# A change to a kernel

A Trainium2 kernel in raw Bass. Each change is traced through the code before it is run; then its result is given, and at the end why.

## The inputs

From the reference program:

~~~python
kernel_name = 'mk_vit_tower_postln_d1_tok_img2048_r4_3fd0f7'
~~~

The reference program's inputs, by name, type and shape:

~~~text
x: float32 [16, 256, 64, 2]
L0_tok_log_dt: float32 [256]
L0_tok_log_w_real: float32 [256, 64]
L0_tok_w_imag: float32 [256, 64]
L0_attn_ln_w: float32 [512]
L0_attn_ln_b: float32 [512]
L0_attn_W_in: float32 [512, 1536]
L0_attn_W_out: float32 [512, 512]
L0_ffn_w1: float32 [2048, 512]
L0_ffn_g1: float32 [512]
L0_ffn_w2: float32 [2048, 512]
L0_ffn_g2: float32 [512]
L0_ffn_w3: float32 [512, 2048]
L0_ffn_g3: float32 [2048]
~~~

## The kernel

This version passes the check below. Parts that the changes do not touch are left out, as marked.

~~~python
from contextlib import ExitStack
import numpy as np
import concourse.bass as bass
from concourse import mybir
F32 = mybir.dt.float32
F16 = mybir.dt.float16
I32 = mybir.dt.int32
ALU = mybir.AluOpType
ACT = mybir.ActivationFunctionType
AX = mybir.AxisListType
P = 128
B, S, D = 16, 256, 512
N = 64
HEADS, DH = 16, 32
HID = 2048
KD = D // P
LB = 8
LA = D // LB
# ... lines 19 to 57 left out
class Chain:
    def __init__(self, eng, sem, base=0):
        self.eng, self.sem, self.n, self.base = eng, sem, 0, base
    def did(self, ins):
        ins.then_inc(self.sem, 1)
        self.n += 1
        return self.n
    def link(self, ins):
        self.did(ins)
        self.eng.wait_ge(self.sem, self.base + self.n)
def s4d_phase(nc, ps, X, mats, io):
# ... lines 69 to 71 left out
    with ExitStack() as ctx:
        def sb(name, shape, dt=F32):
            return ctx.enter_context(nc.sbuf_tensor(name, shape, dt))
        def sem(name):
            return ctx.enter_context(nc.semaphore(name))
        ca = sb("ca", [P, S, B])
        cb = sb("cb", [P, S, B])
# ... lines 79 to 83 left out
        O = X[:].rearrange("p c t l -> p (c t l)").rearrange("p (c b g) -> p c b g", c=B, b=LB)
# ... lines 85 to 88 left out
        with ExitStack() as pre:
            def tmp(name, shape, dt=F32):
                return pre.enter_context(nc.sbuf_tensor(name, shape, dt))
# ... lines 92 to 107 left out
            with nc.Block() as block:
# ... lines 109 to 121 left out
                def _(pe):
                    pe.wait_ge(s_load, 8 * 16)
                    pe.wait_ge(s_dup, 1)
                    for q in range(2):
                        for hb in range(2):
                            src = wdup[:, q, hb].rearrange("p n r -> p (n r)")
                            ins = pe.transpose(ps[:, q, hb * P:(hb + 1) * P], src, mats[:, 0, :])
                    ins.then_inc(s_wT, 1)
                    for c4 in range(4):
                        pe.wait_ge(s_lc, 4 * 16)
                        for hb in range(2):
# ... lines 133 to 135 left out
                            for c in range(4):
                                ins = pe.transpose(ps[:, 2 + j % 4, c * P:(c + 1) * P], craw[:, 4 * c4 + c, hb, :], mats[:, 0, :])
                            ins.then_inc(s_pe, 1)
# ... lines 139 to 150 left out
                def _(act):
# ... lines 152 to 159 left out
                    for j in range(8):
                        act.wait_ge(s_pe, 9 + j)
                        act.copy(cb[:].rearrange("p h c -> p (h c)")[:, j * 512:(j + 1) * 512], ps[:, 2 + j % 4, :]).then_inc(s_ev, 1)
                    act.wait_ge(s_dve, SMALL_ANGLE)
                    act.activation(sm[3][:], sm[1][:], ACT.Sin).then_inc(s_act, 1)
                    act.activation(sm[4][:], sm[1][:], ACT.Sin, scale=0.5).then_inc(s_act, 1)
                    act.activation(sm[5][:], sm[2][:], ACT.Tanh, scale=0.5).then_inc(s_act, 1)
                    for s in range(3):
                        act.wait_ge(s_dve, TABLE0 + TABLE_OPS * s + 4)
                        act.activation(km[:], km[:], ACT.Sin, scale=-TWO_PI * (1 - 2.0 ** -22), bias=cols[:, 1:2]).then_inc(s_act, 1)
                        act.activation(dc[:], dc[:], ACT.Exp).then_inc(s_act, 1)
                        dsts = [[u2], [v1, v2], [ge1, ge2]][s]
                        first = [0, 1, 3][s]
                        for n, dst in enumerate(dsts):
                            for j in range(4):
                                act.wait_ge(s_pe, 17 + 4 * (first + n) + j)
                                act.copy(dst[:].rearrange("p h l -> p (h l)")[:, j * 512:(j + 1) * 512], ps[:, 2 + j, :]).then_inc(s_ev, 1)
                @block.vector
                def _(dve):
# ... lines 179 to 196 left out
                    th, ang, rho, sin_, half, tanh_, turn, cm1, e1, nr, ni, den, g1, g2 = [x[:] for x in sm]
# ... lines 198 to 251 left out
        with ExitStack() as mn:
            def tmp(name, shape, dt=F32):
                return mn.enter_context(nc.sbuf_tensor(name, shape, dt))
# ... lines 255 to 261 left out
            with nc.Block() as block:
                @block.vector
                def _(dve):
                    def step(i, k, warm):
                        h = bass.ds(i * HC, HC)
                        n = i + 1
                        if warm:
                            dve.wait_ge(s_mm, i - 1)
                        dve.tensor_tensor(rr[:, k].rearrange("p h (a c) -> p h a c", a=8), u1[:, h, :].unsqueeze(3).to_broadcast([P, HC, 8, 8]),
                                          v1[:, h, :].unsqueeze(2).to_broadcast([P, HC, 8, 8]), ALU.mult).then_inc(s_ra, 1)
                        dve.tensor_tensor(t1[:, k], ca[:, h, :].unsqueeze(3).to_broadcast([P, HC, B, LB]),
                                          ge1[:, h, :].unsqueeze(2).to_broadcast([P, HC, B, LB]), ALU.mult).then_inc(s_t1, 1)
                        dve.wait_ge(s_ra, n)
                        dve.wait_ge(s_rb, n)
                        dve.tensor_tensor(rr[:, k], rr[:, k], ra[:, k], ALU.add).then_inc(s_rr, 1)
# ... lines 277 to 282 left out
                def _(pool):
                    def step(i, k, warm):
                        h = bass.ds(i * HC, HC)
                        if warm:
                            pool.wait_ge(s_rr, i - 1)
                        pool.tensor_tensor(ra[:, k].rearrange("p h (a c) -> p h a c", a=8), u2[:, h, :].unsqueeze(3).to_broadcast([P, HC, 8, 8]),
                                           v2[:, h, :].unsqueeze(2).to_broadcast([P, HC, 8, 8]), ALU.mult).then_inc(s_rb, 1)
                        if warm:
                            pool.wait_ge(s_mm, i - 1)
                        pool.tensor_tensor(t2[:, k], cb[:, h, :].unsqueeze(3).to_broadcast([P, HC, B, LB]),
                                           ge2[:, h, :].unsqueeze(2).to_broadcast([P, HC, B, LB]), ALU.mult).then_inc(s_t2, 1)
# ... lines 294 to 299 left out
                def _(pe):
                    def step(i, k, warm):
                        if warm:
                            pe.wait_ge(s_out, i - 1)
                        pe.wait_ge(s_rr, i + 1)
                        pe.wait_ge(s_t1, i + 1)
                        pe.wait_ge(s_t2, i + 1)
                        for h in range(HC):
                            half = slice(LA * (h % 2), LA * (h % 2) + LA)
                            out = ps[half, k, (h // 2) * P:(h // 2) * P + P]
                            pe.matmul(out, rr[:, k, h, :], t1[:, k, h].rearrange("p c b -> p (c b)"), start=True, stop=False, skip_group_check=True)
                            ins = pe.matmul(out, rr[:, k, h, :], t2[:, k, h].rearrange("p c b -> p (c b)"), start=False, stop=True, skip_group_check=True)
                        ins.then_inc(s_mm, 1)
# ... lines 313 to 318 left out
                    for c in range(B):
                        for q in range(2):
# ... lines 321 to 323 left out
                            for b in range(4):
                                ins = pe.transpose(ps[:, bank, b * P:(b + 1) * P], O[:, c, 4 * q + b, :], mats[:, 0, :])
                            ins.then_inc(s_tp, 1)
                @block.scalar
                def _(act):
                    def step(i, k):
                        act.wait_ge(s_mm, i + 1)
                        act.copy(O[:, :, :, bass.ds(i * (HC // 2), HC // 2)].rearrange("p c b g -> p g c b"),
                                 ps[:, k, :].rearrange("p (g c b) -> p g c b", g=HC // 2, c=B)).then_inc(s_out, 1)
# ... lines 333 to 346 left out
def attention_weights(nc, ps, io, wi_hi, wi_lo, wo_hi, wo_lo, bias, unq, uno):
    with ExitStack() as ctx:
        def sb(name, shape, dt=F32):
            return ctx.enter_context(nc.sbuf_tensor(name, shape, dt))
        def sem(name):
            return ctx.enter_context(nc.semaphore(name))
# ... lines 353 to 369 left out
        with nc.Block() as block:
# ... lines 371 to 378 left out
            def _(pe):
                pe.wait_ge(w_bias_cols, KD)
                for n in range(3):
                    for k in range(KD):
                        ins = pe.matmul(ps[:, n, :], lnb_b[:, k, :], wi[:, k, n * D:(n + 1) * D], start=(k == 0), stop=(k == KD - 1))
                ins.then_inc(w_bias_done, 1)
# ... lines 385 to 397 left out
            def _(dve):
# ... lines 399 to 412 left out
                dve.tensor_reduce(mx[:, 0:1], aw[:], AX.X, ALU.max, apply_absolute_value=True).then_inc(w_max, 1)
# ... lines 414 to 433 left out
def attention_phase(nc, ps, X, mats, io):
    SCALE = 1.0 / float(np.sqrt(DH))
    ROT = DH // 2
    KM = 96
    with ExitStack() as ctx:
        def sb(name, shape, dt=F32):
            return ctx.enter_context(nc.sbuf_tensor(name, shape, dt))
        def sem(name):
            return ctx.enter_context(nc.semaphore(name))
        wi_hi, wi_lo = sb("wi_hi", [P, KD, 3 * D], F16), sb("wi_lo", [P, KD, 3 * D], F16)
        wo_hi, wo_lo = sb("wo_hi", [P, KD, D], F16), sb("wo_lo", [P, KD, D], F16)
        bias = sb("qkv_bias", [P, 3, D])
        unq, uno = sb("unq", [P, 1]), sb("uno", [P, 1])
        attention_weights(nc, ps, io, wi_hi, wi_lo, wo_hi, wo_lo, bias, unq[:], uno[:])
        rope = sb("rope", [P, 3, 2, ROT // 2])
        ident16 = sb("ident16", [P, P], F16)
        ones = sb("ones", [P, DH])
        held = sb("held", [P, 2])
        half = sb("minus_half", [P, 2])
        xh = sb("xh", [P, 2, D])
        xT_hi, xT_lo = sb("xT_hi", [P, KD, S], F16), sb("xT_lo", [P, KD, S], F16)
# ... lines 455 to 457 left out
        qs = sb("qs", [P, 2, HEADS, 3, DH], F16)
        ks = sb("ks", [P, 2, HEADS, 3, DH], F16)
        QT, KT = sb("QT", [P, HEADS, S], F16), sb("KT", [P, HEADS, S], F16)
        mneg = sb("mneg", [P, 2, HEADS], F16)
        mrow = sb("mrow", [P, S], F16)
# ... lines 463 to 465 left out
        CT_hi, CT_lo = sb("CT_hi", [P, 4, S], F16), sb("CT_lo", [P, 4, S], F16)
# ... lines 467 to 479 left out
        def uses(cur, nxt, nn, prev):
# ... lines 481 to 486 left out
            if nn:
                order += [("X", 0), ("X", 1)]
            return {u: n for n, u in enumerate(order)}
        PER = len(uses(True, True, True, True))
        class Ring:
            def __init__(self, c, cur, nxt, nn, prev):
                self.at = uses(cur, nxt, nn, prev)
                if isinstance(c, int):
                    before = {-1: 2, 0: PER, B - 2: PER * (B - 2) + PER - 2, B - 1: PER * (B - 1) + PER - 4, B: PER * (B - 1) + PER - 2}[c]
                    self.base = before // 2
# ... lines 497 to 504 left out
        def bank16(bank):
            return ps[:, bank, :].bitcast(F16)
        def run(eng, it):
            it(-1, False, True, True, False)
            it(0, True, True, True, False)
            with eng.Fori(1, B - 2) as c:
                it(c, True, True, True, True)
            it(B - 2, True, True, False, True)
            it(B - 1, True, False, False, True)
            it(B, False, False, False, True)
        with nc.Block() as block:
# ... lines 516 to 521 left out
            def _(pool):
                pool.memset(ones[:], 1.0).then_inc(a_set, 1)
                pool.memset(half[:], -0.5).then_inc(a_set, 1)
                pool.wait_ge(a_set, 2)
                pool.wait_ge(a_stat, 6)
                pool.tensor_tensor(rs1[:], ve1[:], half[:], ALU.pow).then_inc(a_pow1, 1)
                def it(c, cur, nxt, nn, prev):
# ... lines 529 to 538 left out
                    if prev:
                        pool.wait_ge(a_stat2, 6 * c)
                        pool.tensor_tensor(rs2[:], ve2[:], half[:], ALU.pow).then_inc(a_pow2, 1)
# ... lines 542 to 546 left out
                    if nn:
                        pool.wait_ge(a_stat, 6 * (c + 3))
                        pool.tensor_tensor(rs1[:], ve1[:], half[:], ALU.pow).then_inc(a_pow1, 1)
# ... lines 550 to 552 left out
                run(pool, it)
            @block.tensor
            def _(pe):
                pe.wait_ge(a_const, 3 * 16)
                pe.wait_ge(a_set, 2)
                def transpose_x(r, b):
                    for t in range(2):
                        bank, s, n = r.of("X", t)
                        if not (isinstance(n, int) and n == 0):
                            pe.wait_ge(ring_free[s], n)
                        pe.wait_ge(a_xh, 2 * b + t + 1)
                        for k in range(KD):
                            ins = pe.transpose(ps[:, bank, k * P:(k + 1) * P], xh[:, t, k * P:(k + 1) * P], mats[:, 0, :])
                        ins.then_inc(ring_full[s], 1)
                def three(out, lhs, rhs):
                    (ah, al), (bh, bl) = lhs, rhs
                    for k in range(KD):
                        pe.matmul(out, ah(k), bh(k), start=(k == 0), stop=False)
                        pe.matmul(out, ah(k), bl(k), start=False, stop=False)
                    for k in range(KD):
                        ins = pe.matmul(out, al(k), bh(k), start=False, stop=(k == KD - 1))
                    return ins
# ... lines 575 to 581 left out
                def it(c, cur, nxt, nn, prev):
# ... lines 583 to 595 left out
                    for j in range(8):
                        if cur:
# ... lines 598 to 602 left out
                            for h in range(4):
                                hh = 4 * (j // 2) + h
                                ins = pe.matmul(ps[:, 2 * (j % 2) + h // 2, (h % 2) * S:(h % 2) * S + S],
                                                QT[0:KM, hh, q0:q0 + P], KT[0:KM, hh, :], start=True, stop=True)
                            ins.then_inc(a_max, 1)
# ... lines 608 to 611 left out
                    if cur:
# ... lines 613 to 615 left out
                        mbank = bank16(CTX0 + 1)
                        for t in range(2):
                            ins = pe.transpose(mbank[KM:KM + HEADS, t * P:(t + 1) * P], mneg[:, t, :], ident16[:])
                        ins.then_inc(a_mT, 1)
                    if nxt:
                        project(r, ("E", 3), 1, 1)
                    def context(g):
# ... lines 623 to 630 left out
                        for part in range(2):
                            for kt in range(2):
                                for h in range(4):
                                    hh = 4 * g + h
                                    lhs = V[:, kt, hh * DH:(hh + 1) * DH] if part == 0 else ones[:]
                                    ins = pe.matmul(ps[32 * h:32 * h + 32, bank, part * S:(part + 1) * S], lhs,
                                                    PT[:, (hh // 2) % 4, hh % 2, kt, :], start=(kt == 0), stop=(kt == 1),
                                                    skip_group_check=True)
                        ins.then_inc(a_pv, 1)
                    def scores(y):
                        if y >= 2:
                            pe.wait_ge(a_exp, 8 * c + y - 1)
                        for h in range(2):
                            for kt in range(2):
                                hh = 2 * y + h
                                ins = pe.matmul(ps[:, 2 * (y % 2) + h, kt * S:(kt + 1) * S], KT[0:KM + HEADS, hh, kt * P:(kt + 1) * P],
                                                QT[0:KM + HEADS, hh, :], start=True, stop=True)
                        ins.then_inc(a_st, 1)
                    def stacks(i):
# ... lines 650 to 656 left out
                        for h in range(8):
                            hh = 8 * (i % 2) + h
                            ins = pe.transpose(bank16(bank)[0:KM, h * P:(h + 1) * P], src[:, t, hh].rearrange("p s d -> p (s d)"), ident16[:])
                        ins.then_inc(ring_full[s], 1)
# ... lines 661 to 687 left out
                run(pe, it)
            @block.scalar
            def _(act):
                def x_hi(r, b):
                    for t in range(2):
                        bank, s, n = r.of("X", t)
                        act.wait_ge(ring_full[s], n + 1)
                        act.copy(xT_hi[:, :, t * P:(t + 1) * P], ps[:, bank, :].rearrange("p (k q) -> p k q", k=KD)).then_inc(a_xhi, 1)
                def it(c, cur, nxt, nn, prev):
                    r = Ring(c, cur, nxt, nn, prev)
                    def high(t):
                        act.wait_ge(a_rope, 8 * (c + 1) + 4 * t + 4)
                        for q, (dst, first, second) in enumerate(((qs, 0, 2), (ks, 0, 1))):
                            act.copy(dst[:, t, :, first, :], qk[:, t, q, :].rearrange("p (h d) -> p h d", h=HEADS)).then_inc(a_hi, 1)
                        for q, (dst, first, second) in enumerate(((qs, 0, 2), (ks, 0, 1))):
                            act.copy(dst[:, t, :, second, :], qk[:, t, q, :].rearrange("p (h d) -> p h d", h=HEADS)).then_inc(a_dup, 1)
                    def exps(g):
                        for pr in range(2):
# ... lines 706 to 709 left out
                            act.activation(PT[:, y % 4].rearrange("p h k q -> p h (k q)"), ps[:, PAIRS[pr], :], ACT.Exp,
                                           scale=SCALE).then_inc(a_exp, 1)
# ... lines 712 to 714 left out
                    def stack_out(i):
                        bank, s, m = r.of("T", i)
                        act.wait_ge(ring_full[s], m + 1)
                        t, half = i // 4, 8 * (i % 2)
                        dst = QT if i % 4 < 2 else KT
                        act.copy(dst[0:KM, half:half + 8, t * P:(t + 1) * P],
                                 bank16(bank)[0:KM, :].rearrange("p (h q) -> p h q", h=8)).then_inc(ring_free[s], 1)
# ... lines 722 to 750 left out
                run(act, it)
            @block.vector
            def _(dve):
                tt, ts, stt = dve.tensor_tensor, dve.tensor_scalar, dve.scalar_tensor_tensor
                def normalise(b):
                    n = 6 * b
                    if not isinstance(b, int) or b:
                        dve.wait_ge(a_xh, 2 * b)
                    for t in range(2):
                        dve.bn_stats(st1[:, t, :], X[:, b, t, :]).then_inc(a_stat, 1)
# ... lines 761 to 766 left out
                def normalised(b):
# ... lines 768 to 770 left out
                    for t in range(2):
                        ts(xh[:, t, :], X[:, b, t, :], mv1[:, t, 0:1], rx1[:, t:t + 1], ALU.subtract, ALU.mult).then_inc(a_xh, 1)
                def x_lo(r, b):
                    for t in range(2):
                        bank, s, n = r.of("X", t)
                        dve.wait_ge(a_xhi, 2 * b + 1 + t)
                        tt(xT_lo[:, :, t * P:(t + 1) * P], ps[:, bank, :].rearrange("p (k q) -> p k q", k=KD),
                           xT_hi[:, :, t * P:(t + 1) * P], ALU.subtract).then_inc(ring_free[s], 1)
                def it(c, cur, nxt, nn, prev):
                    r = Ring(c, cur, nxt, nn, prev)
                    def row_max(j):
                        dve.wait_ge(a_max, 8 * c + j + 1)
                        dve.tensor_reduce(mneg[:, j % 2, 4 * (j // 2):4 * (j // 2) + 4],
                                          ps[:, PAIRS[j % 2], :].rearrange("p b (h k) -> p (b h) k", h=2), AX.X, ALU.max,
                                          negate=True).then_inc(a_red, 1)
                    def qk_out(j):
                        bank, s, m = r.of("E", j)
                        dve.wait_ge(ring_full[s], m + 1)
                        stt(out=qk[:, j // 2, j % 2, :], in0=ps[:, bank, :], scalar=unq[:, 0:1], in1=bias[:, j % 2, :],
# ... lines 790 to 814 left out
                    def residual(t):
                        bank, s, m = r.of("O", t)
                        dve.wait_ge(ring_full[s], m + 1)
                        stt(out=z[:, t, :], in0=ps[:, bank, :], scalar=uno[:, 0:1], in1=X[:, c - 1, t, :], op0=ALU.mult, op1=ALU.add).then_inc(ring_free[s], 1)
                        dve.wait_ge(ring_free[s], m + 1)
                        dve.bn_stats(st2[:, t, :], z[:, t, :]).then_inc(a_stat2, 1)
# ... lines 821 to 828 left out
                    for j in range(8):
                        if cur:
                            row_max(j)
                        if prev and j == 1:
                            residual(0)
                        if nxt and j in (3, 5):
                            qk_out(j // 2 - 1)
                    if cur:
                        dve.wait_ge(a_mT, c + 1)
                        dve.tensor_copy(mrow[KM:KM + HEADS, :], bank16(CTX0 + 1)[KM:KM + HEADS, 0:S]).then_inc(a_m1, 1)
# ... lines 839 to 844 left out
                    if prev:
                        residual(1)
# ... lines 847 to 862 left out
                    if nxt:
                        for t in range(2):
                            bank, s, m = r.of("V", t)
                            dve.wait_ge(ring_full[s], m + 1)
                            stt(out=V[:, t, :], in0=ps[:, bank, :], scalar=2.0 ** -16, in1=bias[:, 2, :], op0=ALU.mult, op1=ALU.add).then_inc(ring_free[s], 1)
                    if nn:
                        x_lo(r, c + 2)
                def second_norm(b):
                    dve.wait_ge(a_pow2, b + 1)
                    for t in range(2):
                        ts(X[:, b, t, :], z[:, t, :], mv2[:, t, 0:1], rs2[:, t:t + 1], ALU.subtract, ALU.mult).then_inc(a_h, 1)
# ... lines 874 to 877 left out
                run(dve, it)
def ffn_weight_phase(nc, ps, mats, io, w1T, w2T, w3T, atanh):
    PIECE, PIECES = 1024, HID * D // P // 1024
    HALVINGS = 3
    with ExitStack() as ctx:
        def sb(name, shape, dt=F32):
            return ctx.enter_context(nc.sbuf_tensor(name, shape, dt))
        def sem(name):
            return ctx.enter_context(nc.semaphore(name))
        raw = sb("w_raw", [P, 2, PIECES * PIECE])
        tern = sb("w_tern", [P, PIECES * PIECE], F16)
        ident16 = sb("w_ident16", [P, P], F16)
# ... lines 890 to 898 left out
        def bank16(bank):
            return ps[:, bank, :].bitcast(F16)
        def out_of(w, i):
            if w < 2:
                return (w1T, w2T)[w][:, i % KD, (i // KD) * 1024:(i // KD + 1) * 1024]
            return w3T[:, 2 * i:2 * i + 2, :].rearrange("p k o -> p (k o)")
        with nc.Block() as block:
# ... lines 906 to 917 left out
            def _(pe):
                pe.wait_ge(g_ones, 1)
                pe.wait_ge(g_id, 16)
                for w in range(3):
                    pe.wait_ge(g_sum, w + 1)
                    pe.matmul(ps[:, 0, w:w + 1], ones[:], rs[:, w:w + 1], start=True, stop=True).then_inc(g_tot, 1)
                    for i in range(8):
                        pe.wait_ge(g_tern, PIECES * w + (PIECES if w == 2 else PIECES // 2 * (i // KD + 1)))
# ... lines 926 to 928 left out
                        for b in range(8):
                            if w < 2:
                                at = (8 * (i // KD) + b) * D + (i % KD) * P
                            else:
                                at = (b % 4) * HID + (2 * i + b // 4) * P
                            ins = pe.transpose(bank16(2 + n % 4)[:, b * P:(b + 1) * P], tern[:, at:at + P], ident16[:])
                        ins.then_inc(g_T, 1)
            @block.scalar
            def _(act):
                for w in range(3):
                    act.wait_ge(g_inv, w + 1)
                    for i in range(PIECES):
                        cols = slice(i * PIECE, (i + 1) * PIECE)
                        act.activation(raw[:, w % 2, cols], raw[:, w % 2, cols], ACT.Tanh, scale=inv[:, w:w + 1]).then_inc(g_tanh, 1)
                    for i in range(1, 8, 2):
                        act.wait_ge(g_T, 8 * w + i + 1)
                        act.copy(out_of(w, i), bank16(2 + i % 4)[:, :]).then_inc(g_Ta, 1)
# ... lines 946 to 949 left out
            def _(dve):
# ... lines 951 to 953 left out
                def total(w):
                    dve.wait_ge(g_load[w], 16)
                    L(dve.tensor_reduce(part[:], raw[:, w % 2, :].rearrange("p (a b) -> p a b", a=16), AX.X, ALU.add, apply_absolute_value=True))
                    dve.tensor_reduce(rs[:, w:w + 1], part[:], AX.X, ALU.add).then_inc(g_sum, 1)
# ... lines 958 to 961 left out
                for w in range(3):
# ... lines 963 to 969 left out
                    for i in range(0, 8, 2):
                        dve.wait_ge(g_T, 8 * w + i + 1)
                        dve.tensor_copy(out_of(w, i), bank16(2 + i % 4)[:, :]).then_inc(g_Tv, 1)
# ... lines 973 to 987 left out
                    L(stt(out=a[4][:], in0=a[4][:], scalar=1.0 / k, in1=a[3][:], op0=ALU.add, op1=ALU.mult))
                L(stt(out=atanh, in0=a[4][:], scalar=1.0, in1=s, op0=ALU.add, op1=ALU.mult))
                L(ts(atanh, atanh, 2.0 ** HALVINGS, None, ALU.mult))
def ffn_phase(nc, ps, X, io, w1T, w2T, w3T, atanh, out):
    ROUND = MAGIC + 0x6600
    OFFSET = 1536.0
    RMS_EPS = 1e-8
    CHUNKS = HID // 512
    with ExitStack() as ctx:
        def sb(name, shape, dt=F32):
            return ctx.enter_context(nc.sbuf_tensor(name, shape, dt))
        def sem(name):
            return ctx.enter_context(nc.semaphore(name))
        g12 = sb("g12", [P, 2, D])
        g3 = sb("g3", [P, HID])
        at127 = sb("at127", [P, 3])
        half, held = sb("f_halfb", [P, 1]), sb("f_held", [P, 1])
        off = sb("f_off", [P, 2])
# ... lines 1006 to 1012 stand in the diff
        v = sb("f_vv", [P, HID])
        u3 = sb("f_u3b", [P, HID])
        q3 = sb("f_q3b", [P, HID])
        low, low3 = q[:].bitcast(F16).rearrange("p i (d w) -> p i d w", w=2)[:, :, :, 0], q3[:].bitcast(F16).rearrange("p (d w) -> p d w", w=2)[:, :, 0]
        q3T = sb("f_q3Tb", [P, HID // P, P], F16)
        z = sb("f_zb", [P, D])
        amax = sb("f_amaxb", [P, 2])
        ssum, msq, rms = sb("f_ssum", [P, 1]), sb("f_msq", [P, 1]), sb("f_rms", [P, 1])
        top, topr = sb("f_top", [P, 2]), sb("f_topr", [P, 2])
        s12 = sb("f_s12", [P, 2])
        d12 = sb("f_d12", [P, 2, 2])
        ss3, am3 = sb("f_ss3", [P, CHUNKS]), sb("f_am3b", [P, CHUNKS])
        t3 = [sb(f"f_t3{i}", [P, 1]) for i in range(8)]
        rms3 = sb("f_rms3", [P, 1])
        s3 = sb("f_s3b", [P, 1])
        d3 = sb("f_d3b", [P, 2])
        st, mv, ve, rz = sb("f_stb", [P, 6]), sb("f_mv", [P, 2]), sb("f_ve", [P, 1]), sb("f_rz", [P, 1])
        names = ("f_const f_set f_half f_u f_am f_ssq f_pow f_sc f_q f_qT f_qTo f_a f_b f_silu f_v f_sq f_u3 f_am3 f_s3 f_pow3 "
                 "f_q3 f_q3T f_q3oa f_q3ov f_y f_z f_st f_powz f_h f_out").split()
        K = {n: sem(n + "_s") for n in names}
# ... lines 1033 to 1048 stand in the diff
                sp.dma_start(ident16[:], io["c_ident16"]).then_inc(K["f_const"], 16)
                for i, name in enumerate(("L0_ffn_g1", "L0_ffn_g2")):
                    sp.dma_start(g12[:, i, :], io[name].rearrange("(o d) -> o d", o=1).broadcast_to([P, D])).then_inc(K["f_const"], 16)
                sp.dma_start(g3[:], io["L0_ffn_g3"].rearrange("(o d) -> o d", o=1).broadcast_to([P, HID])).then_inc(K["f_const"], 16)
                def store(c):
                    sp.wait_ge(K["f_h"], 2 * (c + 1))
                    sp.dma_start(out[c].rearrange("(p t) d -> p t d", t=2), X[:, c]).then_inc(K["f_out"], 16)
                with sp.Fori(0, B) as c:
                    store(c)
                sp.wait_ge(K["f_out"], 16 * B)
            @block.gpsimd
            def _(pool):
# ... lines 1061 to 1108 stand in the diff
                            pe.wait_ge(K[("f_q3oa", "f_q3ov")[b]], T)
                        for k in range(8):
# ... lines 1111 to 1117 stand in the diff
                        if k % 8 == 0:
# ... lines 1119 to 1125 stand in the diff
                        for i, (wT, full, free) in enumerate(((w1T, "f_a", "f_silu"), (w2T, "f_b", "f_v"))):
# ... lines 1127 to 1146 stand in the diff
                def sum_squares(c, t, T):
                    if not (isinstance(T, int) and T == 0):
                        act.wait_ge(K["f_ssq"], T)
                    act.activation(sqx[:], X[:, c, t, :], ACT.Square, accum_out=ssum[:]).then_inc(K["f_ssq"], 1)
                def quantise(T):
# ... lines 1152 to 1160 stand in the diff
                def square(T, j):
                    act.wait_ge(K["f_v"], CHUNKS * T + j + 1)
# ... lines 1163 to 1199 stand in the diff
                tt, ts, stt = dve.tensor_tensor, dve.tensor_scalar, dve.scalar_tensor_tensor
                ts(at127[:], atanh, 1.0 / 127, None, ALU.mult).then_inc(K["f_set"], 1)
                def front_a(c, t, T):
                    dve.wait_ge(K["f_u"], 2 * T + 2)
                    dve.tensor_reduce(amax[:], u[:], AX.X, ALU.max, apply_absolute_value=True).then_inc(K["f_am"], 1)
                    dve.wait_ge(K["f_ssq"], T + 1)
                    ts(msq[:], ssum[:], 1.0 / D, RMS_EPS, ALU.mult, ALU.add).then_inc(K["f_sc"], 1)
                def front_b(c, t, T):
                    n = SC * T
                    dve.wait_ge(K["f_am"], T + 1)
                    dve.wait_ge(K["f_pow"], T + 1)
                    ts(top[:], amax[:], rms[:], 1e-4, ALU.mult, ALU.max).then_inc(K["f_sc"], 1)
                    dve.wait_ge(K["f_sc"], n + 2)
# ... lines 1213 to 1218 stand in the diff
                    dve.tensor_reduce(am3[:, j:j + 1], u3[:, 512 * j:512 * j + 512], AX.X, ALU.max, apply_absolute_value=True).then_inc(K["f_am3"], 1)
                def finish(c, t, T):
                    dve.wait_ge(K["f_powz"], T + 1)
                    ts(X[:, c, t, :], z[:], mv[:, 0:1], rz[:], ALU.subtract, ALU.mult).then_inc(K["f_h"], 1)
                    dve.wait_ge(K["f_h"], T + 1)
                def residual(c, t, T):
                    n = ST * T
                    dve.wait_ge(K["f_y"], T + 1)
                    stt(out=z[:], in0=ps[:, 6, :], scalar=d3[:, t:t + 1], in1=X[:, c, t, :], op0=ALU.mult, op1=ALU.add).then_inc(K["f_z"], 1)
                    dve.wait_ge(K["f_z"], T + 1)
                    dve.bn_stats(st[:], z[:]).then_inc(K["f_st"], 1)
                    dve.wait_ge(K["f_st"], n + 1)
                    dve.memset(held[:], 0.0).then_inc(K["f_st"], 1)
                    dve.bn_aggr(mv[:], st[:]).then_inc(K["f_st"], 1)
                    dve.wait_ge(K["f_st"], n + 3)
                    ts(ve[:], mv[:, 1:2], LN_EPS, None, ALU.add).then_inc(K["f_st"], 1)
# ... lines 1235 to 1262 stand in the diff
                        ins.then_inc(K["f_s3"], 1)
                        if wait:
                            dve.wait_ge(K["f_s3"], n + k)
                    dve.wait_ge(K["f_sq"], CHUNKS * T + 4)
# ... lines 1267 to 1277 stand in the diff
                    step(7, ts(x[6], x[5], 1e-4, None, ALU.max))
                    step(8, dve.reciprocal(x[7], x[6]))
# ... lines 1280 to 1295 stand in the diff
                finish(B - 1, 1, 2 * B - 1)
def program(nc, io, out):
    with ExitStack() as ctx:
        X = ctx.enter_context(nc.sbuf_tensor("X", [P, B, 2, D], F32))
        mats = ctx.enter_context(nc.sbuf_tensor("mats", [P, 5, P], F32))
        ps = ctx.enter_context(nc.psum_tensor("ps", [P, 8, 512], F32))
        s4d_phase(nc, ps, X, mats, io)
        attention_phase(nc, ps, X, mats, io)
        w1T = ctx.enter_context(nc.sbuf_tensor("w1T", [P, KD, HID], F16))
        w2T = ctx.enter_context(nc.sbuf_tensor("w2T", [P, KD, HID], F16))
        w3T = ctx.enter_context(nc.sbuf_tensor("w3T", [P, HID // P, D], F16))
        atanh = ctx.enter_context(nc.sbuf_tensor("atanh", [P, 3], F32))
        ffn_weight_phase(nc, ps, mats, io, w1T, w2T, w3T, atanh[:])
        ffn_phase(nc, ps, X, io, w1T, w2T, w3T, atanh[:], out)
_INS = ["x", "L0_tok_log_dt", "L0_tok_log_w_real", "L0_tok_w_imag", "L0_attn_ln_w", "L0_attn_ln_b", "L0_attn_W_in",
        "L0_attn_W_out", "L0_ffn_w1", "L0_ffn_g1", "L0_ffn_w2", "L0_ffn_g2", "L0_ffn_w3", "L0_ffn_g3"]
def kernel(**inputs):
    import concourse.bacc as bacc
    from concourse.bass_utils import run_bass_kernel_spmd
    nc = bacc.Bacc("TRN2", target_bir_lowering=False, num_devices=1)
    arrays = {name: np.ascontiguousarray(inputs[name]) for name in _INS}
    arrays.update(shape_constants())
    io = {name: nc.dram_tensor(name, a.shape, mybir.dt.from_np(a.dtype), kind="ExternalInput").ap() for name, a in arrays.items()}
    out = nc.dram_tensor("out", (B, S, D), F32, kind="ExternalOutput").ap()
# ... lines 1320 to 1322 left out
~~~

## The check

Each version is built for the chip and then run in the instruction-level simulator with its race detector on. The run must end, and the outputs must be finite and agree with the reference within bounds. A version can fail by a data race, a semaphore race, a deadlock, NaN or inf, wrong values, a read of memory that it has not written, or a refusal by the build. The simulator fills memory that was never written with NaN and refuses most reads of bytes that still belong to an earlier tile. The race detector takes semaphore waits and drains, with what follows from them, as order. Queue order serves between TensorE's matmuls and transposes, except in the row-tile case below; on another engine it does not order a compute instruction's write after an earlier compute instruction's read, whatever the distance. It also counts as data races, when nothing orders them, two engines on one PSUM bank and 32-partition quadrant, reads included; two matmuls from different row tiles of one tiling mode into one bank and quadrant; and two Pool instructions in which different Q7 cores both read or both write the same 16 partitions, the cores being counted from each operand's start partition. A wait on an engine's compute instruction covers its earlier compute instructions. Most reads of SBUF or PSUM bytes last written under another tensor's name are refused, padding included.

## Change 1, to the kernel above

~~~diff
--- before.py
+++ after.py
@@ -1006,7 +1006,7 @@
         ident16 = sb("f_ident16", [P, P], F16)
         u = sb("f_u", [P, 2, D])
         q = sb("f_qq", [P, 2, D])
-        qT = sb("f_qT", [P, 2, KD, P], F16)
+        qT = sb("f_qT", [P, 2, 2, KD, P], F16)
         sqx = sb("f_sqx", [P, D])
         sq = sb("f_sqo", [P, 2, 512])
         gate = sb("f_gate", [P, 2, 512])
@@ -1033,16 +1033,16 @@
         SC, S3, ST = 5, 10, 4
         def bank16(bank):
             return ps[:, bank, :].bitcast(F16)
-        def run(eng, tile):
-            tile(0, 0, False, True, True, False)
-            tile(0, 1, True, True, True, False)
-            with eng.Fori(1, B - 1) as c:
-                tile(c, 0, True, True, True, True)
-                tile(c, 1, True, True, True, True)
-            tile(B - 1, 0, True, False, True, True)
-            tile(B - 1, 1, True, False, False, True)
-        def before(c, t):
-            return (c, 0) if t else (c - 1, 1)
+        def run(tile):
+            def all_tiles(eng):
+                tile(0, 0, 0, True, True)
+                tile(0, 1, 1, True, True)
+                with eng.Fori(1, B - 1) as c:
+                    tile(c, 0, 2, True, True)
+                    tile(c, 1, 2, True, True)
+                tile(B - 1, 0, 2, False, True)
+                tile(B - 1, 1, 2, False, False)
+            return all_tiles
         with nc.Block() as block:
             @block.sync
             def _(sp):
@@ -1061,48 +1061,53 @@
                 pool.memset(half[:], -0.5).then_inc(K["f_half"], 1)
                 pool.wait_ge(K["f_half"], 1)
                 pool.wait_ge(K["f_const"], 4 * 16)
-                def gains(c, t, T, first):
-                    if not first:
+                def gains(c, t, T):
+                    if not (isinstance(T, int) and T == 0):
                         pool.wait_ge(K["f_q"], 2 * T)
                     for i in range(2):
                         pool.tensor_tensor(u[:, i, :], X[:, c, t, :], g12[:, i, :], ALU.mult).then_inc(K["f_u"], 1)
                 def power_front(T):
                     pool.wait_ge(K["f_sc"], SC * T + 1)
                     pool.tensor_tensor(rms[:], msq[:], half[:], ALU.pow).then_inc(K["f_pow"], 1)
-                def tile(c, t, back, front, ahead, both):
+                def power_last(T):
+                    pool.wait_ge(K["f_st"], ST * T + 4)
+                    pool.tensor_tensor(rz[:], ve[:], half[:], ALU.pow).then_inc(K["f_powz"], 1)
+                def tile(c, t, back, front, ahead):
                     T = 2 * c + t
-                    for j in range(CHUNKS):
+                    def gain3(j):
                         pool.wait_ge(K["f_v"], CHUNKS * T + j + 1)
                         cols = slice(512 * j, 512 * j + 512)
                         pool.tensor_tensor(u3[:, cols], v[:, cols], g3[:, cols], ALU.mult).then_inc(K["f_u3"], 1)
                     if front:
-                        gains(c + 1, t, T + 2, False)
-                    pool.wait_ge(K["f_s3"], S3 * T + 4)
-                    pool.tensor_tensor(rms3[:], t3[2][:], half[:], ALU.pow).then_inc(K["f_pow3"], 1)
+                        gains(c + 1, t, T + 2)
+                    if back:
+                        pool.wait_ge(K["f_q3"], T)
+                    gain3(0)
+                    if back == 2:
+                        power_last(T - 2)
+                    gain3(1)
                     if front:
                         power_front(T + 2)
-                    if back:
-                        power_last(T - 1)
-                def power_last(T):
-                    pool.wait_ge(K["f_st"], ST * T + 4)
-                    pool.tensor_tensor(rz[:], ve[:], half[:], ALU.pow).then_inc(K["f_powz"], 1)
+                    gain3(2)
+                    gain3(3)
+                    pool.wait_ge(K["f_s3"], S3 * T + 3)
+                    pool.tensor_tensor(rms3[:], t3[2][:], half[:], ALU.pow).then_inc(K["f_pow3"], 1)
                 for T in range(2):
-                    gains(0, T, T, T == 0)
+                    gains(0, T, T)
                     power_front(T)
-                run(pool, tile)
+                run(tile)(pool)
+                power_last(2 * B - 2)
                 power_last(2 * B - 1)
             @block.tensor
             def _(pe):
                 pe.wait_ge(K["f_const"], 4 * 16)
-                def inputs(T, first):
+                def inputs(T):
                     pe.wait_ge(K["f_q"], 2 * T + 2)
-                    if not first:
-                        pe.wait_ge(K["f_qTo"], T)
                     for i in range(2):
                         for k in range(KD):
                             ins = pe.transpose(bank16(7)[:, (KD * i + k) * P:(KD * i + k + 1) * P], low[:, i, k * P:(k + 1) * P], ident16[:])
                     ins.then_inc(K["f_qT"], 1)
-                def last_product(T, c, t, fill):
+                def hidden(T):
                     pe.wait_ge(K["f_q3"], T + 1)
                     for b in range(2):
                         if not (isinstance(T, int) and T == 0):
@@ -1111,7 +1116,7 @@
                             kk = 8 * b + k
                             ins = pe.transpose(bank16(4 + b)[:, k * P:(k + 1) * P], low3[:, kk * P:(kk + 1) * P], ident16[:])
                         ins.then_inc(K["f_q3T"], 1)
-                    fill()
+                def last_product(T):
                     if not (isinstance(T, int) and T == 0):
                         pe.wait_ge(K["f_z"], T)
                     for k in range(HID // P):
@@ -1119,7 +1124,7 @@
                             pe.wait_ge(K[("f_q3oa", "f_q3ov")[k // 8]], T + 1)
                         ins = pe.matmul(ps[:, 6, :], q3T[:, k, :], w3T[:, k, :], start=(k == 0), stop=(k == HID // P - 1))
                     ins.then_inc(K["f_y"], 1)
-                def tile(c, t, back, front, ahead, both):
+                def tile(c, t, back, front, ahead):
                     T = 2 * c + t
                     pe.wait_ge(K["f_qTo"], T + 1)
                     for j in range(CHUNKS):
@@ -1127,20 +1132,19 @@
                             if not (isinstance(T, int) and T == 0 and j < 2):
                                 pe.wait_ge(K[free], CHUNKS * T + j - 1)
                             for k in range(KD):
-                                ins = pe.matmul(ps[:, 2 * i + j % 2, :], qT[:, i, k, :], wT[:, k, 512 * j:512 * j + 512],
+                                ins = pe.matmul(ps[:, 2 * i + j % 2, :], qT[:, t, i, k, :], wT[:, k, 512 * j:512 * j + 512],
                                                 start=(k == 0), stop=(k == KD - 1))
                             ins.then_inc(K[full], 1)
-                    def fill():
-                        if ahead:
-                            inputs(T + 1, False)
+                        if ahead and j == 1:
+                            inputs(T + 1)
+                        if back and j == 2:
+                            hidden(T - 1)
                     if back:
-                        cb, tb = before(c, t)
-                        last_product(T - 1, cb, tb, fill)
-                    else:
-                        fill()
-                inputs(0, True)
-                run(pe, tile)
-                last_product(2 * B - 1, B - 1, 1, lambda: None)
+                        last_product(T - 1)
+                inputs(0)
+                run(tile)(pe)
+                hidden(2 * B - 1)
+                last_product(2 * B - 1)
             @block.scalar
             def _(act):
                 act.wait_ge(K["f_set"], 3)
@@ -1152,9 +1156,12 @@
                     act.wait_ge(K["f_sc"], SC * T + 4)
                     for i in range(2):
                         act.activation(q[:, i, :], u[:, i, :], ACT.Identity, scale=s12[:, i:i + 1], bias=off[:, 0:1]).then_inc(K["f_q"], 1)
-                def inputs_out(T):
+                def inputs_out(T, t):
                     act.wait_ge(K["f_qT"], T + 1)
-                    act.activation(qT[:].rearrange("p i k q -> p (i k q)"), bank16(7)[:, :], ACT.Identity, bias=off[:, 1:2]).then_inc(K["f_qTo"], 1)
+                    act.activation(qT[:, t].rearrange("p i k q -> p (i k q)"), bank16(7)[:, :], ACT.Identity, bias=off[:, 1:2]).then_inc(K["f_qTo"], 1)
+                def quantise_hidden(T):
+                    act.wait_ge(K["f_s3"], S3 * T + 9)
+                    act.activation(q3[:], u3[:], ACT.Identity, scale=s3[:], bias=off[:, 0:1]).then_inc(K["f_q3"], 1)
                 def q3_out(T):
                     act.wait_ge(K["f_q3T"], 2 * T + 2)
                     act.activation(q3T[:, 0:8, :].rearrange("p k q -> p (k q)"), bank16(4)[:, :], ACT.Identity, bias=off[:, 1:2]).then_inc(K["f_q3oa"], 1)
@@ -1163,37 +1170,38 @@
                     if not (isinstance(T, int) and T == 0 and j < 2):
                         act.wait_ge(K["f_sq"], CHUNKS * T + j - 1)
                     act.activation(sq[:, j % 2, :], v[:, 512 * j:512 * j + 512], ACT.Square, accum_out=ss3[:, j:j + 1]).then_inc(K["f_sq"], 1)
-                def tile(c, t, back, front, ahead, both):
+                def tile(c, t, back, front, ahead):
                     T = 2 * c + t
                     def silu(j):
                         act.wait_ge(K["f_a"], CHUNKS * T + j + 1)
                         if not (isinstance(T, int) and T == 0 and j < 2):
                             act.wait_ge(K["f_v"], CHUNKS * T + j - 1)
                         act.activation(gate[:, j % 2, :], ps[:, j % 2, :], ACT.Silu, scale=d12[:, t, 0:1]).then_inc(K["f_silu"], 1)
+                    if front:
+                        sum_squares(c + 1, t, T + 2)
                     silu(0)
+                    if back:
+                        quantise_hidden(T - 1)
                     silu(1)
                     square(T, 0)
                     silu(2)
+                    if ahead:
+                        inputs_out(T + 1, 1 - t)
                     square(T, 1)
+                    if back:
+                        q3_out(T - 1)
                     silu(3)
                     square(T, 2)
                     square(T, 3)
-                    if back:
-                        q3_out(T - 1)
-                    if front:
-                        sum_squares(c + 1, t, T + 2)
-                    act.wait_ge(K["f_s3"], S3 * T + 9)
-                    act.activation(q3[:], u3[:], ACT.Identity, scale=s3[:], bias=off[:, 0:1]).then_inc(K["f_q3"], 1)
-                    if ahead:
-                        inputs_out(T + 1)
                     if front:
                         quantise(T + 2)
                 sum_squares(0, 0, 0)
                 quantise(0)
                 sum_squares(0, 1, 1)
-                inputs_out(0)
+                inputs_out(0, 0)
                 quantise(1)
-                run(act, tile)
+                run(tile)(act)
+                quantise_hidden(2 * B - 1)
                 q3_out(2 * B - 1)
             @block.vector
             def _(dve):
@@ -1213,6 +1221,7 @@
                     dve.reciprocal(topr[:], top[:]).then_inc(K["f_sc"], 1)
                     dve.wait_ge(K["f_sc"], n + 3)
                     ts(s12[:], topr[:], rms[:], 127.0, ALU.mult, ALU.mult).then_inc(K["f_sc"], 1)
+                def front_c(t):
                     tt(d12[:, t, :], top[:], at127[:, 0:2], ALU.mult).then_inc(K["f_sc"], 1)
                 def largest(T, j):
                     dve.wait_ge(K["f_u3"], CHUNKS * T + j + 1)
@@ -1235,28 +1244,29 @@
                 def q3_out(T):
                     dve.wait_ge(K["f_q3T"], 2 * T + 2)
                     ts(q3T[:, 8:16, :].rearrange("p k q -> p (k q)"), bank16(5)[:, :], -OFFSET, None, ALU.add).then_inc(K["f_q3ov"], 1)
-                def tile(c, t, back, front, ahead, both):
+                def tile(c, t, back, front, ahead):
                     T = 2 * c + t
-                    cb, tb = before(c, t)
                     def value(j):
                         dve.wait_ge(K["f_silu"], CHUNKS * T + j + 1)
                         dve.wait_ge(K["f_b"], CHUNKS * T + j + 1)
                         tt(v[:, 512 * j:512 * j + 512], ps[:, 2 + j % 2, :], gate[:, j % 2, :], ALU.mult).then_inc(K["f_v"], 1)
-                    if back:
-                        dve.wait_ge(K["f_q3"], T)
                     value(0)
-                    if back and not (isinstance(T, int) and T < 2):
-                        cc, tc = before(cb, tb)
-                        finish(cc, tc, T - 2)
+                    if back == 2:
+                        residual(c - 1, t, T - 2)
                     value(1)
+                    if front:
+                        front_a(c + 1, t, T + 2)
                     largest(T, 0)
                     value(2)
+                    if back == 2:
+                        finish(c - 1, t, T - 2)
                     largest(T, 1)
-                    value(3)
                     if back:
                         q3_out(T - 1)
+                    if front:
+                        front_b(c + 1, t, T + 2)
+                    value(3)
                     largest(T, 2)
-                    largest(T, 3)
                     n = S3 * T
                     x = [a[:] for a in t3]
                     def step(k, ins, wait=True):
@@ -1267,11 +1277,10 @@
                     step(1, dve.tensor_reduce(x[0], ss3[:], AX.X, ALU.add))
                     d2 = d12[:, t, 1:2]
                     step(2, ts(x[1], x[0], d2, 1.0 / HID, ALU.mult, ALU.mult))
+                    step(3, ts(x[2], x[1], d2, RMS_EPS, ALU.mult, ALU.add), False)
+                    largest(T, 3)
                     dve.wait_ge(K["f_am3"], CHUNKS * T + 4)
-                    step(3, dve.tensor_reduce(x[3], am3[:], AX.X, ALU.max))
-                    step(4, ts(x[2], x[1], d2, RMS_EPS, ALU.mult, ALU.add))
-                    if front:
-                        front_a(c + 1, t, T + 2)
+                    step(4, dve.tensor_reduce(x[3], am3[:], AX.X, ALU.max), False)
                     dve.wait_ge(K["f_pow3"], T + 1)
                     step(5, tt(x[4], rms3[:], d2, ALU.mult))
                     step(6, tt(x[5], x[4], x[3], ALU.mult))
@@ -1280,16 +1289,16 @@
                     step(9, ts(s3[:], x[7], x[4], 127.0, ALU.mult, ALU.mult), False)
                     step(10, tt(d3[:, t:t + 1], x[6], at127[:, 2:3], ALU.mult))
                     if front:
-                        front_b(c + 1, t, T + 2)
-                    if back:
-                        residual(cb, tb, T - 1)
+                        front_c(t)
                 dve.memset(off[:, 0:1], ROUND).then_inc(K["f_set"], 1)
                 dve.memset(off[:, 1:2], -OFFSET).then_inc(K["f_set"], 1)
                 dve.wait_ge(K["f_set"], 3)
                 for T in range(2):
                     front_a(0, T, T)
                     front_b(0, T, T)
-                run(dve, tile)
+                    front_c(T)
+                run(tile)(dve)
+                residual(B - 1, 0, 2 * B - 2)
                 finish(B - 1, 0, 2 * B - 2)
                 q3_out(2 * B - 1)
                 residual(B - 1, 1, 2 * B - 1)
~~~

### Trace

1. Hunks in order.
   - `qT` gains a leading `t` axis, 2048 to 4096 bytes per partition.
   - `run` becomes `run(tile)(eng)` with `back` 0/1/2, and `before` goes.
   - Pool: `gains` moves to the tile start, a `f_q3` wait appears, `power_last(T-2)` and `power_front(T+2)` sit between `gain3` calls, and pow3 waits `S3*T+3`.
   - PE: `inputs(T+1)` comes after j=1 without its `f_qTo` wait. `hidden(T-1)` comes after j=2, `last_product(T-1)` last. Banks 7, 4, 5, 6.
   - ACT: `sum_squares`, `quantise_hidden`, `inputs_out`, `q3_out` move.
   - DVE: `residual(T-2)`, `finish(T-2)`, `front_a/b` move, `front_c` is split off, steps 3 and 4 swap, and the `f_q3` wait before `value(0)` goes.
   - Tails gain `power_last(2B-2)`, `quantise_hidden`, `hidden`, `residual(2B-2)`.

2. Trips. T runs 0 (back 0), 1 (back 1), 2..31 (back 2). `front` holds for T=0..29, giving fronts 2..31. `ahead` holds for 0..30, giving inputs 1..31. `hidden` and `last_product` cover 0..30 in tiles 1..31 and 31 in the tail. `residual`, `power_last` and `finish` cover 0..29 in tiles 2..31, then 30 and 31 in the tails. Every index is issued once, in ascending order. In the loop `c-1, t` is tile T-2 exactly.

3. Space. X 65536, mats 2560, three weights 49152, g12 and g3 12288, ident16 256, u, q, qT 12288, sqx 2048, sq and gate 8192, v, u3, q3 24576, q3T 4096, z 2048 come to 183040 bytes plus small tiles. The Trainium skill puts about 208 KiB as usable, so there is room.

4. Does `qT` overwrite something still read? `inputs_out(T+1, 1 - t)` writes the half that tile T-1's matmuls read. ACT has by then waited `f_a` at 4T+3 in `silu(2)`, a PE increment after all matmuls of T-1. PE reads `qT[:, t]` of T after `pe.wait_ge(K["f_qTo"], T + 1)`. At T=1, half 1 was filled by `inputs_out(1, 1)` in tile 0.

5. Bank 7 lost a wait: can `inputs(T+1)` overwrite it while ACT reads `inputs_out(T)`? PE waits `f_qTo` ≥ T+1 at the head of tile T, and that is the increment of `inputs_out(T)`, so the wait was redundant. `q` is rewritten by `quantise(T+2)` at the end of ACT tile T, after `inputs_out(T+1)` waited `f_qT` ≥ T+2.

6. `f_sc` counts. `front_a` gives 5T+1, `front_b` +2, +3, +4, `front_c` +5. `quantise` waits 5T+4. Does ACT's `silu(T+2)` see `d12` written at +5? In ACT tile T+1 `silu(2)` waits `f_v` ≥ 4(T+1)+1, `value(0)` of T+1, queued on DVE behind `front_c` of T+2. At start, `quantise(1)` waits 9, covering `front_c(0)` at 5; `front_c(1)` at 10 precedes `value(0)` of T=0, which tile 0's `silu(2)` waits for.

7. `d12` on DVE itself. Step 2 at T=31 reads `d12[:, 1, 1:2]`, written at the end of tile 29. Is a completion wait between? DVE's `value(2)` of tile 30 waits for `silu(2)`, which waited for `value(0)` of 30, later than `front_c(31)`. For earlier tiles, the next `front_b` waits `f_pow`, behind a pool wait on `f_sc` 5(T+1)+1. The overwrite by `front_c(T+2)` follows step 10's wait and `value(3)`'s wait for all four silus of T.

8. `top`, now read late: `front_b(T+3)` rewrites it in tile T+1 after `f_pow` ≥ T+4, which implies `f_sc` ≥ 5(T+3)+1, past `front_c(T+2)`. `rms` has the same guard. `s12`: `front_a(T+3)` waits `f_u`, whose gains waited `f_q` ≥ 2(T+3), so `quantise(T+2)` has read it. `u` is guarded by that same wait. `ssum`: `sum_squares(T+2)` opens ACT tile T, after `quantise(T+1)` waited `f_sc` 5(T+1)+4, past the `msq` that reads it.

9. The removed DVE `f_q3` wait: what did it guard? `v` columns: readers of T-1 are gain3 (DVE waited `f_u3` 4T in `largest(T-1,3)`) and squares (waited `f_sq` 4T). `s3`: step 9 of T overwrites what `quantise_hidden(T-1)` reads, but `q3_out(T-1)` earlier in the tile waits `f_q3T` 2T, and PE raised it after `f_q3` ≥ T. `u3`: pool now has `pool.wait_ge(K["f_q3"], T)`, and q3(T-1) came after all `largest` of T-1.

10. `q3` and `q3T`. `quantise_hidden(T)` in ACT tile T+1 rewrites q3 after `q3_out(T-1)`'s wait only, or later? `hidden(T-1)` read it, and `f_q3T` 2T covers that read. `q3_out(T-1)` writes q3T; `last_product(T-2)` closed PE tile T-1, ahead of `hidden(T-1)`, and MATMULs complete in program order per the Trainium skill. Banks 4 and 5 are held by the `f_q3oa`/`f_q3ov` wait.

11. Bank 6 and z. `last_product(T-1)` waits `f_z` ≥ T-1, hence `residual(T-2)`, which is in DVE tile T after `value(0)`. That residual waits `f_y` T-1, given at the end of PE tile T-1: no cycle. `z`, `mv`: `finish` waits `f_h`. `rz`: `power_last(T-1)` needs `f_st` of a residual issued after that wait. `d3[:, t]` of T-2 is read before step 10 of T writes it, with `f_z` waited between.

12. Steps 3 and 4. Step 3 gives 10T+3, pool waits `S3*T+3` and reads `t3[2]`; matches. Step 4 has no wait, but step 5 waits 10T+5, so step 6 sees x[3]. `am3` is rewritten only in the next tile, after that. `ss3`: `square(T+1, 0)` waits `value(0)` of T+1.

13. Cycle hunt at T=2. Pool: gains(4) need quantise(3), finished in ACT tile 1. ACT: silu(0), then q3(1) needs `f_s3` 19 from DVE tile 1. Pool gain3(0) follows; DVE value(0), residual(0), value(1), front_a(4), largest(0). Pool power_last(0), gain3(1), power_front(4). PE j=2 needs `f_v` 9, then hidden(1) needs `f_q3` 2. ACT silu(2), inputs_out(3), square(1), q3_out(1). DVE value(2), finish(0), largest(1), q3_out(1), front_b(4), value(3). PE j=3 needs `f_v` 10. Every producer is reachable before its consumer.

14. Tail. DVE residual(30) gets `f_y` 31 from PE tile 31. finish(30) gets `f_powz` 31 from the added pool call. hidden(31) gets `f_q3` 32 from ACT's tail, and last_product(31) gets `f_z` 31. Counts meet.

15. Weighing. Nothing found breaks. The riskiest new access is the late `d12` write by `front_c`, read by ACT, which only `f_v` orders; `act.wait_ge(K["f_v"], CHUNKS * T + j - 1)` in `silu(2)` closes it. The forecast is a pass.

Verdict before the run: it passes the check (chance of passing: 88 in 100).

### Result

The version passed the check.

## Why change 1 passed

A near version failed with a data race:

~~~text
RaceCondition: Single-core race (core 0)
WRITE(f_d12) without proper synchronization with prior op READ(f_d12) which is Activation instruction #653, but this WRITE is only synchronized with Activation instructions through #650.
Prior Instruction I-4795 : ACT Activation wait:S[f_v_s]>=2 out=[dt.float32@f_gate_set+512:[[1024, 128], [1, 512]]] in=[dt.float32@ps_set+512:[[4096, 128], [1, 512]], 0, dt.float32@f_d12_set:[[4, 128], [1, 1]], 0] func=ActivationFunctionType.Silu  update:S[f_silu_s]++1
[cut]
~~~

From that version to this one:

~~~diff
--- before.py
+++ after.py
@@ -1222,4 +1222,5 @@
                     dve.wait_ge(K["f_sc"], n + 3)
                     ts(s12[:], topr[:], rms[:], 127.0, ALU.mult, ALU.mult).then_inc(K["f_sc"], 1)
+                def front_c(t):
                     tt(d12[:, t, :], top[:], at127[:, 0:2], ALU.mult).then_inc(K["f_sc"], 1)
                 def largest(T, j):
@@ -1288,4 +1289,6 @@
                     step(9, ts(s3[:], x[7], x[4], 127.0, ALU.mult, ALU.mult), False)
                     step(10, tt(d3[:, t:t + 1], x[6], at127[:, 2:3], ALU.mult))
+                    if front:
+                        front_c(t)
                 dve.memset(off[:, 0:1], ROUND).then_inc(K["f_set"], 1)
                 dve.memset(off[:, 1:2], -OFFSET).then_inc(K["f_set"], 1)
@@ -1294,4 +1297,5 @@
                     front_a(0, T, T)
                     front_b(0, T, T)
+                    front_c(T)
                 run(tile)(dve)
                 residual(B - 1, 0, 2 * B - 2)
~~~

`front_c(t)` rewrites `d12[:, t, :]` for tile T+2 in the slot tile T still uses. `silu(0)` to `silu(3)` read column 0, and `d2` in steps 2, 3 and 5 reads column 1.

What keeps it right is its place after step 10. By then `value(3)` has waited `f_silu` ≥ 4T+4, so all four silu reads are over, and `step(10, ...)` has waited `f_s3` ≥ 10T+10, which covers the DVE reads.

In the near version the write stood in `front_b`, ahead of `value(3)`. At T=0 the last `f_silu` wait before it was 3, in `value(2)`. The message's reader waits `f_v` ≥ 2 and touches `f_gate` +512 and `ps` +512, which is `silu(3)` of T=0, where 4·0+3-1 = 2. ACT #650 is likely `silu(2)`: `inputs_out(1)` and `square(0, 1)` stand between it and #653.

Steps 2, 3 and 5 would also have read tile T+2's scale there (not run).

The rule is the check's: off TensorE, queue order does not order a compute instruction's write after an earlier compute instruction's read; semaphore waits and drains, with what follows from them, do, on one engine and across engines.

On a chip. No chip run of this version is shown, and a pass in the simulator leaves that open.

The trace in hindsight. The forecast was right. Step 7 decided it: "follows step 10's wait and value(3)'s wait for all four silus of T", exactly the read the near version left open.

Step 15 is false where it says "which only `f_v` orders". `quantise(T+3)` in ACT tile T+1 waits `f_sc` ≥ 5(T+3)+4, and `front_c(T+2)` brings it to 5(T+3), so `f_sc` orders that write too. Only for `front_c(31)` is there no later quantise; there `f_v` orders it. Step 15 also ranked the read after the write as riskiest; the near version broke the write after the read.

The other counts hold, 183040 included. The pass settles, for the simulator, the cycle hunt of step 13.

To carry over. When a prefetch for a later tile moves earlier in a software pipeline, check each write into a slot shared by parity against the current tile's last reader on every engine, and find the wait that covers that reader rather than the one before it.
